# A change to a kernel

A Trainium2 kernel in raw Bass. Each change is traced through the code before it is run; then its result is given, and at the end why.

## The inputs

From the reference program:

~~~python
kernel_name = 'mk_adaln_ffn_d1_seqx_r4_ede8f9'
_drawn_inputs = setup_inputs
def setup_inputs(seed: int=0):
    np.random.seed(seed)
    _w = jnp.asarray
    def _rec_inputs():
        import jax
        import jax.numpy as jnp
        _rk = jax.random.key(seed)
        x = -0.000125 + 0.9999 * jax.random.normal(jax.random.fold_in(_rk, 1), (32, 256, 256), jnp.float32)
        _lenS = 256 - jax.random.randint(jax.random.fold_in(_rk, 7), (32,), 0, max(1, 256 // 4) + 1, jnp.int32)
        _lenS2 = 256 - jax.random.randint(jax.random.fold_in(_rk, 8), (32,), 0, max(1, 256 // 4) + 1, jnp.int32)
        cond_1024 = 0.00513981 + 1.0024 * jax.random.normal(jax.random.fold_in(_rk, 11), (32, 256), jnp.float32)
        return (x, cond_1024)
    x, cond_1024 = _rec_inputs()
    def _L0_cond_setup():
        import jax, jax.numpy as jnp
        import numpy as np
        IN_FEATURES = 256
        OUT_FEATURES = 256
        BATCH = 32
        SEQ = 256
        EPS = 1e-08
        key = jax.random.key(seed)
        k1, k2, k3 = jax.random.split(key, 3)
        Efou = jax.random.normal(k1, (BATCH, SEQ, IN_FEATURES), dtype=jnp.float32)
        y = jax.random.normal(k2, (BATCH, IN_FEATURES), dtype=jnp.float32)
        weight = jax.random.normal(k3, (IN_FEATURES, OUT_FEATURES), dtype=jnp.float32)
        return {'Efou': Efou, 'y': y, 'weight': weight}
    _L0_cond_all = _L0_cond_setup()
    _L0_cond_in = {k: v for k, v in _L0_cond_all.items() if k in ('weight',)}
    del _L0_cond_all
    def _L0_ffn_setup():
        import jax, jax.numpy as jnp
        import numpy as np
        B, S, D = (4, 512, 256)
        EXP = 4
        H = EXP * D
        E = 8
        TOP_K = 2
        key = jax.random.key(seed)
        ks = jax.random.split(key, 8)
        scale1 = 1.0 / np.sqrt(D)
        scale2 = 1.0 / np.sqrt(H)
        x = jax.random.normal(ks[0], (B, S, D), dtype=jnp.float32)
        W1 = jax.random.uniform(ks[1], (E, D, H), jnp.float32, -scale1, scale1)
        b1 = jax.random.uniform(ks[2], (E, H), jnp.float32, -scale1, scale1)
        W2 = jax.random.uniform(ks[3], (E, H, D), jnp.float32, -scale2, scale2)
        b2 = jax.random.uniform(ks[4], (E, D), jnp.float32, -scale2, scale2)
        Wr = jax.random.uniform(ks[5], (D, E), jnp.float32, -scale1, scale1)
        br = jax.random.uniform(ks[6], (E,), jnp.float32, -scale1, scale1)
        return {'input_emb': x, 'W1': W1, 'b1': b1, 'W2': W2, 'b2': b2, 'Wr': Wr, 'br': br}
    _L0_ffn_all = _L0_ffn_setup()
    _L0_ffn_in = {k: v for k, v in _L0_ffn_all.items() if k in ('W1', 'b1', 'W2', 'b2', 'Wr', 'br')}
    del _L0_ffn_all
    return {'x': x, 'cond_1024': cond_1024, 'L0_cond_weight': _L0_cond_in['weight'], 'L0_ffn_W1': _L0_ffn_in['W1'], 'L0_ffn_b1': _L0_ffn_in['b1'], 'L0_ffn_W2': _L0_ffn_in['W2'], 'L0_ffn_b2': _L0_ffn_in['b2'], 'L0_ffn_Wr': _L0_ffn_in['Wr'], 'L0_ffn_br': _L0_ffn_in['br']}
def setup_inputs(seed=0):
    import zlib
    import numpy as np
    out = dict(_drawn_inputs(seed))
    spreads = {}
    factors = {'L0_ffn_b1': 5.447, 'L0_ffn_b2': 4.419}
    for name, (base, spread) in spreads.items():
        noise = np.random.default_rng([zlib.crc32(name.encode()), seed]).standard_normal(out[name].shape)
        drawn = base * np.exp(spread * noise) if base else spread * noise
        out[name] = jnp.asarray(drawn.astype(out[name].dtype))
    for name, factor in factors.items():
        out[name] = (out[name] * factor).astype(out[name].dtype)
    return out
~~~

## The kernel

This version passes the check below. Parts that the changes do not touch are left out, as marked.

~~~python
import concourse.bass as bass
from concourse import mybir
from contextlib import ExitStack
def bass_adaln_moe_ffn(
    nc: bass.Bass,
    x: bass.AP,
    xT: bass.AP,
    condT: bass.AP,
    w: bass.AP,
    wT: bass.AP,
    wr: bass.AP,
    br: bass.AP,
# ... lines 13 to 17 left out
):
# ... lines 19 to 25 left out
    ds = bass.ds
    P = 128
    T, D = x.shape
    DC = D // P
    B = condT.shape[2]
    S = T // B
    ST = S // P
    NT = T // P
    E = br.shape[0]
    HC = b1.shape[2]
    NQ = experts.shape[1]
    CQ = HC // NQ
    QW = experts.shape[3]
    W1Q = DC * CQ * P
    TOPK = 2
    Q = (out.shape[0] - T) // P
    TB = Q * P
    UNITS = TOPK * T // P
    QB = 2
    TBT = QB * P
# ... lines 46 to 48 left out
    NSC = Q * NA + QB * (MAXB - NA)
# ... lines 50 to 55 left out
    LAG = 2
    LAG_WIDE = 3
    NHP = 3
    NHX = 4
    HP = 2
# ... lines 61 to 71 left out
    GT = U * ST
    NG = NT // GT
    HT = NT // 2
# ... lines 75 to 78 left out
    TG = P // JW
    NTG = NT // TG
    HG = NTG // 2
# ... lines 82 to 89 left out
    HPT = 3
# ... lines 91 to 102 left out
    with ctx:
        def sb(name, shape, dt, stack=ctx):
            return stack.enter_context(nc.sbuf_tensor(name, shape, dt))
        def sem(name):
            return ctx.enter_context(nc.semaphore(name))
# ... lines 108 to 117 left out
        b1_all = sb("b1_all", [P, E, HC], f32)
# ... lines 119 to 128 left out
        raw = [sb(f"raw{k}", [P, QW], f32) for k in range(NQ)]
# ... lines 130 to 132 left out
        w_parts = [sb(f"w_parts{k}", [P, 2, QW], f32r) for k in range(NQ // 2)]
# ... lines 134 to 158 left out
        before = sb("before", [P, P], bf16)
# ... lines 160 to 189 left out
        began = sb("began", [P, NQ], f32)
# ... lines 191 to 226 left out
        w_parts += [sb(f"w_parts{k}", [P, 2, QW], f32r, stage_b) for k in range(NQ // 2, NQ)]
        w_hi = [parts[:, 0, :] for parts in w_parts]
        w_lo = [parts[:, 1, :] for parts in w_parts]
        h = [sb(f"h{i}", [P, TB], f32, stage_b) for i in range(NHP)]
        h_hi = [sb(f"h_hi{i}", [P, TB], f32r, stage_b) for i in range(NHX)]
        h_lo = [sb(f"h_lo{i}", [P, TB], f32r, stage_b) for i in range(NHX)]
        z_hi = sb("z_hi", [P, DC, TB], f32r, stage_b)
        z_lo = sb("z_lo", [P, DC, TB], f32r, stage_b)
# ... lines 235 to 246 left out
        def x_slot(j):
            if j % NXS < U // XG:
                return x_buf[:, j % NXS]
            return raw[2 + j % NXS - U // XG][:].rearrange("p (c s) -> p c s", c=DC)
        psum = ctx.enter_context(nc.psum_tensor("psum", [P, 8, 512], f32))
        bank = [psum[:, i, :] for i in range(8)]
# ... lines 253 to 279 left out
        h_ps = [bank[i] for i in range(HPT)]
        y_ps = [bank[NHP + q] for q in range(Q)]
        zt_ps = [bank[NHP + Q + c] for c in range(DC)]
        zt_last = [bank[NHP - 1 + c][:, 0:P] for c in range(DC)]
# ... lines 284 to 330 left out
        s_away = sem("s_away")
        s_rowhot = sem("s_rowhot")
        s_rowhot2 = sem("s_rowhot2")
        s_expert_bias = sem("s_expert_bias")
        s_part = sem("s_part")
        s_psb = sem("s_psb")
        s_tab = sem("s_tab")
        s_dec = sem("s_dec")
        s_early = sem("s_early")
        s_blocks = sem("s_blocks")
        s_idx_early = sem("s_idx_early")
        s_idx = sem("s_idx")
        s_raw = [sem(f"s_raw{k}") for k in range(NQ)]
        s_whi = sem("s_whi")
        s_wlo = sem("s_wlo")
        s_idxg = sem("s_idxg")
        s_idxp = sem("s_idxp")
        s_get = sem("s_get")
        s_first = [sem(f"s_first{q}") for q in range(Q)]
        s_hhi_act = sem("s_hhi_act")
        s_put = sem("s_put")
        s_zt = sem("s_zt")
        s_zhi = sem("s_zhi")
        s_zlo = sem("s_zlo")
        s_zt_part = sem("s_zt_part")
        s_zhi_part = sem("s_zhi_part")
        s_zlo_part = sem("s_zlo_part")
        s_rnext = sem("s_rnext")
        s_rcur = sem("s_rcur")
        s_b2r = sem("s_b2r")
        s_h1 = sem("s_h1")
        s_relu = sem("s_relu")
        s_hhi = sem("s_hhi")
        s_hlo = sem("s_hlo")
        s_h2 = sem("s_h2")
        s_rows_done = sem("s_rows_done")
# ... lines 367 to 372 stand in the diff
        N_BIAS = 2
        N_EARLY = 2
        N_BLOCKS = 5
        def back(c, n=NHP):
            return n if c >= n else c + 1 + (HC - 1 - c) % n
        def tiles_of(b, tail):
            return QB * b + MOVED if tail else Q * b
        def by_tile(a):
            return a.rearrange("p e n -> p n e")
        def last_of(eng):
            eng.wait_ge(s_blocks, N_BLOCKS)
            return eng.value_load(n_blocks[0:1, 1:2], min_val=NB_MIN - 1 - NA, max_val=MAXB - 1 - NA) + NA
        def row_hot_at(g):
            if g < HG:
                return early_row_hot[g][:]
            return row_hot[(LATE_DVE + LATE_ACT).index(g)][:]
        def is_early(b):
            return isinstance(b, int) and b < N1
        def row_of(b):
            return z_row[b % 2] if is_early(b) else z_row[0]
        def y_at(b):
            if isinstance(b, int) and b == NA - 1:
                return y_other
            return y[b % 2] if isinstance(b, int) and b < N1 - 1 else y[0]
        def rows_here(eng, b, tail=False):
            if tail:
                eng.wait_ge(s_get, b * (16 * QB) + 16 * (QB + MOVED - QB))
            elif isinstance(b, int) and b == 0:
                for q in range(Q):
                    eng.wait_ge(s_first[q], 16)
            else:
                eng.wait_ge(s_get, b * (16 * Q))
        def act_hi(b, c, tail=False):
            if tail:
                return c in TAIL_HI
            return isinstance(b, int) and b < N1 - 1 and c in ACT_HI
        def two_sums(b, tail):
            return not tail and not (isinstance(b, int) and b < N1 - 1)
        def hhi_act(b, c, tail):
            if tail:
                return b * len(TAIL_HI) + (N1 - 1) * len(ACT_HI) - NA * len(TAIL_HI) + TAIL_HI.index(c) + 1
            return b * len(ACT_HI) + ACT_HI.index(c) + 1
        def expert_of(eng, b):
# ... lines 416 to 420 left out
            return eng.value_load(block_expert[0:1, ds(b, 1)], min_val=0, max_val=E - 1)
        def segment_of(eng, b):
            if is_early(b):
                return eng.value_load(early_expert[0:1, b:b + 1], min_val=0, max_val=E - 1)
            return eng.value_load(block_segment[0:1, ds(b, 1)], min_val=0, max_val=NSEG - 1)
        block = ctx.enter_context(nc.Block())
        @block.sync
        def _(sp):
# ... lines 429 to 439 left out
            def store_z(g):
                sp.wait_ge(s_pick, (g + 1) * N_PICK)
                sp.dma_start(z_rows[ds(g * GT * P, GT * P), :].rearrange("(n p) z -> p n z", p=P),
                             z_of_group[g]).then_inc(s_zst[g], 16)
            def load_weights(e, k):
                sp.dma_start(raw[k][:], experts[e, k]).then_inc(s_raw[k], 16)
# ... lines 446 to 479 left out
            sp.dma_start(b1_all[:], b1).then_inc(s_expert_bias, 16)
# ... lines 481 to 491 left out
            for g in range(1, NSEG):
# ... lines 493 to 495 left out
                for k in range(NQ):
                    sp.wait_ge(s_raw[k], g * 16)
                    sp.wait_ge(s_wlo, b * NQ + k + 1)
# ... lines 499 to 501 left out
            for k in range(NQ):
                sp.wait_ge(s_raw[k], NSEG * 16)
        @block.gpsimd
        def _(pool):
# ... lines 506 to 535 left out
            def x_lo_of(b):
                pool.wait_ge(s_xhi, b + 1)
                pool.tensor_tensor(out=x_lo[b % NX][:], in0=x_s[b % NS][:], in1=x_hi[b % NX][:].bitcast(f32),
                                   op=ALU.subtract).then_inc(s_xlo, 1)
# ... lines 540 to 573 left out
            def gather(b, tail=False):
                tiles = QB if tail else Q
                pool.tensor_copy(idx_get[:, 0:tiles], idx_all[:, ds(tiles_of(b, tail), tiles)]).then_inc(s_idxg, 1)
# ... lines 577 to 596 left out
            def scatter_add(b, tail=False):
                tiles = QB if tail else Q
                pool.tensor_copy(idx_put[:, 0:tiles], idx_all[:, ds(tiles_of(b, tail), tiles)]).then_inc(s_idxp, 1)
# ... lines 600 to 648 left out
            pool.tensor_copy(idx_last[:, 0:QB], idx_all[:, ds(tiles_of(last, True), QB)]).then_inc(s_idx_last, 1)
# ... lines 650 to 656 left out
        def _(act):
# ... lines 658 to 695 left out
            def aways(n, r, g, half):
                if half == 0 and n >= 1:
                    act.wait_ge(s_rowhot2, n)
                for t in range(half * TG // 2, (half + 1) * TG // 2):
                    for k in range(TOPK):
                        act.activation(away[:, t, k, :], iota_row[:], ACT.Abs,
                                       bias=neg_row[:, k, (g - r * HG) * TG + t:(g - r * HG) * TG + t + 1]
                                       ).then_inc(s_away, 1)
            def row_hot_of(n):
                act.wait_ge(s_part, HG)
                act.wait_ge(s_away, (n + 1) * TG * TOPK)
                act.activation(row_hot_at(LATE_ACT[n]), away[:], ACT.Relu, bias=ones[:, 0:1],
# ... lines 708 to 715 left out
            def col_of_of(r, o, a):
                act.wait_ge(s_column, 2 * r + o + 1)
                tiles = slice(0, NT if r else HT)
                act.activation(col_of[:, tiles, a, :, o], by_tile(column[o][:, :, tiles]), ACT.Copy,
                               bias=float(o)).then_inc(s_colof, 1)
            def weights_hi(b, k, seg, fresh):
                act.wait_ge(s_raw[k], seg * 16 + 16)
                if not fresh:
                    act.wait_ge(s_h2, (b - 1) * HC + (k + 1) * CQ)
                act.activation(w_hi[k][:], raw[k][:], ACT.Copy).then_inc(s_whi, 1)
            def z_hi_of(b, fresh, width=TB):
                act.wait_ge(s_zt, b + 1)
                if not fresh:
                    act.wait_ge(s_h1, b * HC)
                for c in range(DC):
                    act.activation(z_hi[:, c, 0:width], zt_ps[c][:, 0:width], ACT.Copy).then_inc(s_zhi, 1)
            COPIES = ((0, 4), (0, 6), (1, 0), (1, 4))
            def copy_x(i):
                rows = T // INIT
                act.dma_start(out[ds(i * rows, rows), :], x[ds(i * rows, rows), :]).then_inc(s_init[i * 2 // INIT], 16)
            def second_half(b, c):
# ... lines 737 to 743 left out
                if (b, c) in ((3, 6), (5, 0)):
                    g = 2 if b == 3 else 3
                    act.wait_ge(s_latepick, N_PICK)
                    act.dma_start(z_rows[ds(g * GT * P, GT * P), :].rearrange("(n p) z -> p n z", p=P),
                                  z_of_group[g]).then_inc(s_zst[g], 16)
                if (b, c) == (5, 6):
                    act.wait_ge(s_negrow, 2)
                    aways(0, 1, LATE_ACT[0], 0)
                if (b, c) == (5, 7):
                    aways(0, 1, LATE_ACT[0], 1)
                if b in (6, 7) and c == 4:
                    hot_scaled(1, b - 6)
                if (b, c) == (6, 3):
                    row_hot_of(0)
                if (b, c) == (6, 6):
                    aways(1, 1, LATE_ACT[1], 0)
                if (b, c) == (6, 7):
                    aways(1, 1, LATE_ACT[1], 1)
                if (b, c) == (7, 3):
                    row_hot_of(1)
                if (b, c) == (7, 6):
                    aways(2, 1, LATE_ACT[2], 0)
                if (b, c) == (7, 7):
                    aways(2, 1, LATE_ACT[2], 1)
                if (b, c) == (8, 3):
                    row_hot_of(2)
                if b in (8, 9) and c == 4:
                    for g in range(BG):
                        partial_of(HG + (b - 8) * BG + g)
                if b == 9 and c in (6, 7):
                    col_of_of(1, 0, c - 6)
                if b == 10 and c in (3, 4):
                    col_of_of(1, 1, c - 3)
            def block_of_act(b, fresh, tail=False, final=False, known=None):
                wide = tail or is_early(b)
                width, n_h = (TBT, HPT) if tail else (TB, HP)
                if known is None:
                    e = expert_of(act, b)
                    seg = segment_of(act, b)
                    if not final:
# ... lines 784 to 790 stand in the diff
                    if act_hi(b, c, tail):
                        act.wait_ge(s_h2, b * HC + c + 1 - NHX)
                        act.activation(h_hi[c % NHX][:, 0:width], h_ps[c % n_h][:, 0:width], ACT.Relu,
                                       bias=b1_all[:, ds(e, 1), c]).then_inc(s_hhi_act, 1)
                    act.activation(h[c % NHP][:, 0:width], h_ps[c % n_h][:, 0:width], ACT.Relu,
                                   bias=b1_all[:, ds(e, 1), c]).then_inc(s_relu, 1)
                    if c == 0 and isinstance(b, int) and b < N1:
                        weights_hi(b, 2, seg, fresh)
                    if c == 1 and tail:
                        weights_hi(b, 3, seg, fresh)
                    if c == (2 if tail else 1):
                        act.wait_ge(s_rcur, b + 1)
                        for q in range(QB if tail else Q):
                            act.activation(b2_r[:, q, :], b2_all[:, ds(e, 1), :].rearrange("p a d -> p (a d)"),
                                           ACT.Copy, scale=r_cur[:, q:q + 1]).then_inc(s_b2r, 1)
                    if c == 2 and not tail:
                        weights_hi(b, 3, seg, fresh)
                    if c == (5 if wide else 4) and not final:
                        weights_hi(b + 1, 0, seg_next, False)
                    if c == 5 and not wide:
# ... lines 811 to 818 stand in the diff
                if not (isinstance(b, int) and b < N1 - 1):
                    weights_hi(b + 1, 2, seg_next, False)
            for b in range(HB, HB + NS - 1):
                act.wait_ge(s_zps, b - NS + 1)
                x_s_of(b)
            for b in range(HB, B - NZ):
                z_copy(b)
                if b in AT_SCALED:
                    hot_scaled(0, AT_SCALED.index(b))
                if b == AT_PARTS:
                    for g in range(BG):
                        partial_of(g)
                if b == AT_COLUMN:
                    break
                act.wait_ge(s_zps, b)
                x_s_of(b + NS - 1)
                if b == HB:
                    exps(1)
            for a in range(2):
                col_of_of(0, 0, a)
            for g in range(BG, HG):
                partial_of(g)
            x_s_of(B - 1)
            act.wait_ge(s_early, N_EARLY)
            seg_first = segment_of(act, 0)
            weights_hi(0, 0, seg_first, True)
            weights_hi(0, 1, seg_first, True)
            z_copy(B - 3)
            z_copy(B - 2)
            seg_second = segment_of(act, 1)
            act.wait_ge(s_bias, N_BIAS * 16)
            act.wait_ge(s_expert_bias, 2 * 16)
            act.wait_ge(s_zt_part, 1)
            for c in range(DC):
                act.activation(z_hi[:, c, 0:FIRST_ROWS], zt_ps[c][:, 0:FIRST_ROWS], ACT.Copy).then_inc(s_zhi_part, 1)
            act.wait_ge(s_zt, 1)
            for c in range(DC):
                act.activation(z_hi[:, c, FIRST_ROWS:TB], zt_last[c], ACT.Copy).then_inc(s_zhi, 1)
# ... lines 857 to 866 left out
        def _(dve):
# ... lines 868 to 877 left out
            def w_m_lo(u):
                for c in range(DC):
                    dve.tensor_tensor(out=w_m[u][:, 1, c, 0:D], in0=w_sb[:, c, :],
                                      in1=w_m[u][:, 0, c, 0:D].bitcast(f32), op=ALU.subtract).then_inc(s_w, 1)
# ... lines 882 to 905 left out
            for c in range(DC):
# ... lines 907 to 909 left out
                dve.tensor_tensor(out=m_all[:, 1, c, :], in0=m_ps[c][:, 0:HB * E],
                                  in1=m_all[:, 0, c, :].bitcast(f32), op=ALU.subtract).then_inc(s_w, 1)
# ... lines 912 to 928 left out
            def pick_step(n, g):
                if g < 2:
                    width, tiles, zs = GT, slice(g * GT, (g + 1) * GT), z_of_group[g]
                    tie, rest, prefer_g = tie_ps, rest_ps, prefer_ps
                    counted, base = s_pick, g * N_PICK
                else:
                    width, tiles, zs = HT, slice(HT, NT), z_all[:]
                    tie, rest = tie_late[:], rest_late[:]
                    counted, base = s_latepick, 0
                logit_g, expo_g = logit[:, 0:width], expo[:, 0:width]
# ... lines 939 to 941 left out
                prefer_all = prefer[:].unsqueeze(1).to_broadcast([P, width, E])
                def over_e(a):
                    return a[:, 0:width].unsqueeze(2).to_broadcast([P, width, E])
                if n == 1:
# ... lines 946 to 951 left out
                    bias = bias_ps if g < 2 else br_rep[:].unsqueeze(1).to_broadcast([P, width, E])
                    ins = dve.tensor_tensor(out=rest, in0=scores, in1=bias, op=ALU.add)
                else:
                    dve.wait_ge(counted, base + n - 1)
                if n == 2:
                    ins = dve.tensor_reduce(top[:, 0:width], rest, AX.X, ALU.max)
                if n == 3:
                    ins = dve.tensor_tensor(out=logit_g, in0=rest, in1=over_e(top), op=ALU.subtract)
# ... lines 960 to 963 left out
                if n == 5:
                    ins = dve.tensor_reduce(best[:, 0:width], tie, AX.X, ALU.max)
# ... lines 966 to 970 left out
                if n == 8:
                    ins = dve.tensor_reduce(top2[:, 0:width], rest, AX.X, ALU.max)
# ... lines 973 to 976 left out
                if n == 11:
                    ins = dve.tensor_reduce(best2[:, 0:width], rest, AX.X, ALU.max)
# ... lines 979 to 987 left out
                if n == 15:
                    ins = dve.tensor_reduce(total2[:, 0:width], rest, AX.X, ALU.add)
                if n == 16:
                    ins = dve.reciprocal(inv2[:, 0:width], total2[:, 0:width])
# ... lines 992 to 1002 left out
            def position(n, r):
# ... lines 1004 to 1013 left out
                if n == 2:
                    signal(dve.tensor_tensor(out=ahead[:] if r else ahead_ps, in0=incl[r][:], in1=total_ps,
                                             op=ALU.subtract), s_place)
# ... lines 1017 to 1032 left out
                if n == 9:
                    dve.scalar_tensor_tensor(out=neg_row[:], in0=over[:, 0], scalar=float(P), in1=place[:],
                                             op0=ALU.mult, op1=ALU.subtract).then_inc(s_negrow, 1)
# ... lines 1036 to 1055 left out
            def full_blocks(n):
# ... lines 1057 to 1068 left out
                if n == 5:
                    signal(dve.tensor_tensor(out=full_from[:], in0=ends[:, 0:E], in1=full_ps, op=ALU.subtract), s_block)
# ... lines 1071 to 1078 left out
            def early_experts():
                for k in range(NQ):
                    dve.memset(began[:, k:k + 1], 0.0).then_inc(s_wlo, 1)
# ... lines 1082 to 1155 left out
            def second_half(n):
# ... lines 1157 to 1193 left out
                if n == 36:
                    last(s_block)
                    dve.tensor_tensor(out=late_e[:], in0=nb_e[:], in1=full_e[:], op=ALU.subtract).then_inc(s_block, 1)
# ... lines 1197 to 1207 left out
                if n == 37:
                    last(s_block)
                    dve.tensor_tensor_scan(given_to[:], ones[:, 0:E], give[:], 0.0, ALU.mult, ALU.add).then_inc(s_block, 1)
                    signal(dve.tensor_tensor(out=late_e[:], in0=late_e[:], in1=give[:], op=ALU.subtract), s_block)
# ... lines 1212 to 1228 left out
                if n == 39:
                    last(s_block)
                    signal(dve.tensor_tensor(out=late_e[:], in0=ends[:, E:2 * E], in1=ends[:, E - 1:2 * E - 1],
                                             op=ALU.subtract), s_block)
# ... lines 1233 to 1236 left out
                    dve.tensor_tensor(out=jump[:], in0=ends[:, E - 1:2 * E - 1], in1=ends[:, 0:E],
                                      op=ALU.subtract).then_inc(s_block, 1)
# ... lines 1239 to 1245 left out
                if n == 40:
# ... lines 1247 to 1256 left out
                    signal(dve.scalar_tensor_tensor(out=begin[:], in0=ends[:, 2 * E - 1:NSEG - 1], scalar=float(QB), in1=whole_q[:],
                                                    op0=ALU.mult, op1=ALU.subtract), s_block)
# ... lines 1259 to 1262 left out
                    signal(dve.scalar_tensor_tensor(out=jump_tail[:], in0=jump_tail[:], scalar=float(MOVED), in1=jump[:],
                                                    op0=ALU.add, op1=ALU.subtract), s_block)
# ... lines 1265 to 1289 left out
                    last(s_block)
                    dve.tensor_scalar(block_segment[:], ended[:], float(NSEG - 1), None, ALU.min).then_inc(s_blocks, 1)
                    dve.wait_ge(s_blocks, 4)
                    dve.tensor_single_scalar(block_expert[:], block_segment[:], E - 1, op=ALU.bitwise_and).then_inc(s_blocks, 1)
                if n == 56:
                    dve.wait_ge(s_colps, 2)
                    step(dve.tensor_copy(col_j[:], col_ps[:]), s_colj)
                if 57 <= n <= 60:
                    some = slice((n - 57) * BG, (n - 56) * BG)
                    dve.tensor_tensor(out=col_hot[:, some, :],
                                      in0=iota_col[:].unsqueeze(1).to_broadcast([P, BG, NSC]),
                                      in1=col_j[:, some].unsqueeze(2).to_broadcast([P, BG, NSC]),
                                      op=ALU.is_equal).then_inc(s_colhot, 1)
                if n == 61:
                    dve.wait_ge(s_tab, 2)
                    signal(dve.scalar_tensor_tensor(out=free_id[:], in0=table_ps, scalar=0.0, in1=spare[:, 0:NSC],
                                                    op0=ALU.is_equal, op1=ALU.mult), s_block)
                if n == 62:
                    last(s_block)
                    dve.scalar_tensor_tensor(out=idx_all[:, 0:NSC], in0=free_id[:], scalar=-1.0, in1=table_ps,
                                             op0=ALU.add, op1=ALU.add).then_inc(s_idx, 1)
                    dve.tensor_scalar(idx_all[:, NSC:NSC + Q], spare[:, NSC:NSC + Q], -1.0, None, ALU.add).then_inc(s_idx, 1)
            TURN = ({2: (1, 2), 4: (3,), 5: (4, 5)},
                    {2: (6, 7, 8), 4: (9, 10), 5: (11, 12)},
                    {2: (13,), 4: (14, 15), 5: (16, 17)},
                    {2: (18, 19), 4: (20, 21), 5: (22, 23)},
                    {2: (24, 25, 26), 4: (27,), 5: (28,), 6: (29,)},
                    {2: (30,), 4: (34, 35), 5: (31,)},
                    {2: (32,), 4: (33,), 5: (36, 37)},
                    {2: (38,), 4: (39,), 5: (40,)},
                    {2: (41, 42), 4: (43,), 5: (44, 45)},
                    {2: (46, 47), 4: (48,), 5: (49, 50)},
                    {2: (51,), 4: (52,), 5: (53,), 6: (54,)},
                    {2: (56, 57), 4: (58,), 5: (59, 60)},
                    {2: (61, 62)})
            def weights_lo(b, k):
# ... lines 1326 to 1331 stand in the diff
                    dve.tensor_tensor(out=z_lo[:, c, 0:width], in0=zt_ps[c][:, 0:width], in1=z_hi[:, c, 0:width].bitcast(f32),
                                      op=ALU.subtract).then_inc(s_zlo, 1)
            def take_weights(b, fresh, tail=False, known=None):
                tiles = QB if tail else Q
                e = expert_of(dve, b) if known is None else known
                rows_here(dve, b, tail)
                if not fresh:
                    dve.wait_ge(s_rcur, b)
                dve.tensor_copy(r_next[:, 0:tiles],
                                row_of(b)[:, 0:tiles, ds(e + D, 1)].rearrange("p q a -> p (q a)")).then_inc(s_rnext, 1)
            def y_of(b, counted=s_y, tail=False):
                tiles = QB if tail else Q
                dve.wait_ge(s_b2r, tiles_of(b + 1, tail))
                if tail and isinstance(b, int) and b == NA:
                    dve.wait_ge(s_put, NA * (16 * Q))
                elif tail:
                    dve.wait_ge(s_put, b * (16 * QB) + 16 * (Q + MOVED))
                else:
                    dve.wait_ge(s_put, (b if isinstance(b, int) and b < N1 - 1 else b + 1) * (16 * Q))
                def low_sum(q):
                    dve.scalar_tensor_tensor(out=b2_r[:, q, :], in0=y_ps[q][:, D:2 * D], scalar=r_cur[:, q:q + 1],
                                             in1=b2_r[:, q, :], op0=ALU.mult, op1=ALU.add).then_inc(s_low_sum, 1)
                def whole_sum(q):
                    dve.scalar_tensor_tensor(out=y_at(b)[:, q, :], in0=y_ps[q][:, 0:D], scalar=r_cur[:, q:q + 1],
                                             in1=b2_r[:, q, :], op0=ALU.mult, op1=ALU.add).then_inc(counted, 1)
                two = two_sums(b, tail)
                for q in range(tiles):
                    if q < tiles - 1:
                        dve.wait_ge(s_rows_done, b * (tiles - 1) + q + 1 + (NA * (Q - QB) if tail else 0))
                    else:
                        dve.wait_ge(s_h2, (b + 1) * HC)
                    if not two:
                        whole_sum(q)
                        continue
                    low_sum(q)
                    if q >= 1:
                        dve.wait_ge(s_low_sum, (b - N1 + 1) * Q + q)
                        whole_sum(q - 1)
                if two:
                    dve.wait_ge(s_low_sum, (b - N1 + 2) * Q)
                    whole_sum(tiles - 1)
            def weights_of_block(b, fresh, tail=False):
                dve.wait_ge(s_rnext, b + 1)
                if not fresh:
                    dve.wait_ge(s_y, tiles_of(b, tail))
                dve.tensor_copy(r_cur[:], r_next[:]).then_inc(s_rcur, 1)
            def block_of_dve(b, fresh, tail=False, final=False):
                width = TBT if tail else TB
                wide = tail or is_early(b)
                after_tail = tail and not (isinstance(b, int) and b == NA)
                if after_tail:
                    given = sum(c in TAIL_HI for c in (HC - 2, HC - 1))
                else:
                    given = sum(act_hi(b - 1, c) for c in (HC - 2, HC - 1)) if isinstance(b, int) and b >= 1 else 0
                if not fresh:
                    y_of(b - 1, s_y, after_tail)
# ... lines 1388 to 1393 stand in the diff
                    if act_hi(b, c, tail):
                        dve.wait_ge(s_hhi_act, hhi_act(b, c, tail))
                        given += 1
                    else:
                        dve.tensor_copy(h_hi[i][:, 0:width], h[c % NHP][:, 0:width]).then_inc(s_hhi, 1 + given)
                        given = 0
# ... lines 1400 to 1408 stand in the diff
                    if c == (6 if wide else 4) and not final:
                        weights_lo(b + 1, 0)
                    if c == 5 and not wide:
                        weights_lo(b + 1, 1)
# ... lines 1413 to 1420 stand in the diff
            e_first = expert_of(dve, 0)
            dve.wait_ge(s_first[0], 16)
            weights_lo(0, 0)
            weights_lo(0, 1)
            for c in range(DC):
                dve.wait_ge(s_zhi_part, c + 1)
                dve.tensor_tensor(out=z_lo[:, c, 0:FIRST_ROWS], in0=zt_ps[c][:, 0:FIRST_ROWS],
                                  in1=z_hi[:, c, 0:FIRST_ROWS].bitcast(f32), op=ALU.subtract).then_inc(s_zlo_part, 1)
            for c in range(DC):
                dve.wait_ge(s_zhi, c + 1)
                dve.tensor_tensor(out=z_lo[:, c, FIRST_ROWS:TB], in0=zt_last[c],
                                  in1=z_hi[:, c, FIRST_ROWS:TB].bitcast(f32), op=ALU.subtract).then_inc(s_zlo, 1)
            take_weights(0, True, known=e_first)
            for b in range(N1):
                block_of_dve(b, b == 0)
            with dve.Fori(N1, NA) as b:
                block_of_dve(b, False)
            block_of_dve(NA, False, True)
            block_of_dve(NA + 1, False, True)
            last_block = last_of(dve)
            with dve.Fori(NA + 2, last_block) as b:
                block_of_dve(b, False, True)
            block_of_dve(last_block, False, True, True)
            y_of(last_block, s_y_last, True)
            dve.wait_ge(s_put, last_block * (16 * QB) + 16 * (Q + MOVED + QB))
            dve.tensor_copy(r_cur[:], r_next[:]).then_inc(s_rcur, 1)
        @block.tensor
        def _(pe):
            pe.wait_ge(s_ys, 3)
            for oc in range(DC):
                for c in range(DC):
                    ins = pe.matmul(d_ps[:, oc * B:(oc + 1) * B], w2_sb[:, c, oc * P:(oc + 1) * P], ys2[:, c, :],
                                    start=(c == 0), stop=(c == DC - 1))
            ins.then_inc(s_sum, 1)
            pe.wait_ge(s_const, N_CONST)
            pe.wait_ge(s_d, 5)
# ... lines 1457 to 1530 left out
            def table(r):
                groups, width = (NTG, NSC) if r else (HG, NSC1)
                pe.wait_ge(s_colhot, 1 + 4 * r)
                for g in range(groups):
                    pe.wait_ge(s_psb, g + 1)
                    ins = pe.matmul(table_ps[:, 0:width], partial[:, g * P:(g + 1) * P], (col_hot if r else col_hot_early)[:, g, :],
# ... lines 1537 to 1554 left out
            pe.wait_ge(s_whi, 1)
# ... lines 1556 to 1561 left out
                    for g in range(HG, HG + BG):
                        parts(1, g)
                if (b, c) == (8, 6):
                    for g in range(HG + BG, NTG):
                        parts(1, g)
                if (b, c) == (10, 6):
                    pe.wait_ge(s_psb, NTG)
                    columns(1)
                if (b, c) == (11, 7):
                    table(1)
            def transpose_tile(b, q, c):
                return pe.transpose(zt_ps[c][:, q * P:(q + 1) * P].bitcast(f32r),
                                    row_of(b)[:, q, c * P:(c + 1) * P].bitcast(f32r), ident_r[:])
            def transpose_z(b, tail=False):
                rows_here(pe, b, tail)
                for c in range(DC):
                    for q in range(QB if tail else Q):
                        ins = transpose_tile(b, q, c)
                ins.then_inc(s_zt, 1)
            def w1(part, c, dc):
                o = dc * CQ * P + (c % CQ) * P
                return part[c // CQ][:, o:o + P]
            def w2(part, c):
                o = W1Q + (c % CQ) * D
                return part[c // CQ][:, o:o + D]
            def first_product(b, c, fresh, tail):
                width, n_h = (TBT, HPT) if tail else (TB, HP)
                if c % CQ == 0:
                    pe.wait_ge(s_wlo, (b + 1) * NQ + c // CQ + 1)
                if not (fresh and c < HP):
                    pe.wait_ge(s_relu, b * HC + c + 1 - (back(c, HPT) if tail else HP))
                hp = h_ps[c % n_h][:, 0:width]
                for dc in range(DC):
                    if c == 0:
                        pe.wait_ge(s_zlo, b * DC + dc + 1)
                    pe.matmul(hp, w1(w_hi, c, dc), z_hi[:, dc, 0:width], start=(dc == 0), stop=False)
# ... lines 1598 to 1603 stand in the diff
                yp = y_ps[q][:, 0:D]
                if two:
                    o = W1Q + (c % CQ) * D
                    both = y_ps[q][:, 0:2 * D].rearrange("p (k d) -> p k d", k=2)
                    if c == 0:
                        pe.matmul(both, hi, w_parts[c // CQ][:, :, o:o + D], start=True, stop=False)
                        return pe.matmul(yp, lo, w2(w_hi, c), start=False, stop=False)
                    pe.matmul(yp, lo, w2(w_hi, c), start=False, stop=False)
                    return pe.matmul(both, hi, w_parts[c // CQ][:, :, o:o + D], start=False, stop=(c == HC - 1))
                pe.matmul(yp, hi, w2(w_hi, c), start=(c == 0), stop=False)
                pe.matmul(yp, hi, w2(w_lo, c), start=False, stop=False)
                return pe.matmul(yp, lo, w2(w_hi, c), start=False, stop=(c == HC - 1))
            def second_product(b, c, fresh, tail):
                tiles = QB if tail else Q
                pe.wait_ge(s_hlo, b * HC + c + 1)
                if c == 0 and fresh:
                    pe.wait_ge(s_zcopy, B - HB)
                if c == 0 and not fresh:
                    pe.wait_ge(s_y, tiles_of(b, tail))
                for q in range(tiles):
                    ins = rows_of_product(c, q, two_sums(b, tail))
                    if c == HC - 1 and q < tiles - 1:
                        ins.then_inc(s_rows_done, 1)
                ins.then_inc(s_h2, 1)
# ... lines 1628 to 1634 stand in the diff
                        elif c == HC - 1:
                            ins.then_inc(s_rows_done, 1)
            def block_of_pe(b, fresh, tail=False, final=False, at_rows=4):
                lag = LAG_WIDE if tail or is_early(b) else LAG
# ... lines 1639 to 1646 stand in the diff
                if final:
                    last_products(b, lag)
                    return
                for c in range(HC - lag, HC):
                    second_product(b, c, fresh, tail)
            pe.wait_ge(s_first[0], 16)
            project_plain(B - 1, range(1))
            pe.wait_ge(s_zcopy, B - HB - 1)
            for q in range(Q - 1):
                pe.wait_ge(s_first[q], 16)
                for c in range(DC):
                    ins = transpose_tile(0, q, c)
            ins.then_inc(s_zt_part, 1)
            pe.wait_ge(s_first[Q - 1], 16)
            for c in range(DC):
                ins = pe.transpose(zt_last[c].bitcast(f32r), row_of(0)[:, Q - 1, c * P:(c + 1) * P].bitcast(f32r),
                                   ident_r[:])
            ins.then_inc(s_zt, 1)
            project_plain(B - 1, range(1, ST))
            for b in range(N1):
                block_of_pe(b, b == 0)
            with pe.Fori(N1, NA) as b:
                block_of_pe(b, False)
            last = last_of(pe)
            block_of_pe(NA, False, True)
            block_of_pe(NA + 1, False, True, at_rows=6)
            with pe.Fori(NA + 2, last) as b:
                block_of_pe(b, False, True)
            block_of_pe(last, False, True, True)
def kernel(**inputs):
    import numpy as _np
    import concourse.bacc as _bacc
    from concourse import mybir as _mybir
    from concourse.bass_utils import run_bass_kernel_spmd as _run
    P = 128
    Q = 3
    a = {k: _np.asarray(v) for k, v in inputs.items()}
    x = a["x"]
    B, S, D = x.shape
    w = a["L0_cond_weight"]
    W1, W2 = a["L0_ffn_W1"], a["L0_ffn_W2"]
    E, _, H = W1.shape
    HC, DC, NQ = H // P, D // P, 4
    q1 = W1.reshape(E, DC, P, NQ, H // NQ).transpose(0, 3, 2, 1, 4).reshape(E, NQ, P, -1)
    q2 = W2.reshape(E, NQ, HC // NQ, P, D).transpose(0, 1, 3, 2, 4).reshape(E, NQ, P, -1)
    arrays = {
# ... lines 1693 to 1700 left out
        "b1": a["L0_ffn_b1"].reshape(E, HC, P).transpose(2, 0, 1),
        "b2": a["L0_ffn_b2"],
    }
    NT = B * S // P
# ... lines 1705 to 1716 left out
~~~

## The check

Each version is built for the chip and then run in the instruction-level simulator with its race detector on. The run must end, and the outputs must be finite and agree with the reference within bounds. A version can fail by a data race, a semaphore race, a deadlock, NaN or inf, wrong values, a read of memory that it has not written, or a refusal by the build. The simulator fills memory that was never written with NaN and refuses most reads of bytes that still belong to an earlier tile.

## Change 1, to the kernel above

~~~diff
--- before.py
+++ after.py
@@ -367,6 +367,11 @@
         s_low_sum = sem("s_low_sum")
         s_idx_last = sem("s_idx_last")
         s_y_last = sem("s_y_last")
+        s_wlo_first = sem("s_wlo_first")
+        s_h1_tile = sem("s_h1_tile")
+        s_hhi_tile = sem("s_hhi_tile")
+        s_relu_tile = sem("s_relu_tile")
+        s_hlo_tile = sem("s_hlo_tile")
         s_y = sem("s_y")
         N_CONST = 20
         N_FOLD = 2
@@ -784,7 +789,23 @@
                         seg_next = segment_of(act, b + 1)
                 else:
                     e, seg, seg_next = known
+                def first_tile_of_last(c):
+                    act.wait_ge(s_h1_tile, 1)
+                    act.wait_ge(s_hlo, b * HC + c + 1 - back(c))
+                    act.wait_ge(s_h2, b * HC + c + 1 - NHX)
+                    act.activation(h_hi[c % NHX][:, 0:P], h_ps[c % n_h][:, 0:P], ACT.Relu,
+                                   bias=b1_all[:, ds(e, 1), c]).then_inc(s_hhi_tile, 1)
+                    act.activation(h[c % NHP][:, 0:P], h_ps[c % n_h][:, 0:P], ACT.Relu,
+                                   bias=b1_all[:, ds(e, 1), c]).then_inc(s_relu_tile, 1)
+                    act.wait_ge(s_h1, b * HC + c + 1)
+                    act.activation(h_hi[c % NHX][:, P:width], h_ps[c % n_h][:, P:width], ACT.Relu,
+                                   bias=b1_all[:, ds(e, 1), c]).then_inc(s_hhi_act, 1)
+                    act.activation(h[c % NHP][:, P:width], h_ps[c % n_h][:, P:width], ACT.Relu,
+                                   bias=b1_all[:, ds(e, 1), c]).then_inc(s_relu, 1)
                 for c in range(HC):
+                    if final and c == HC - 1:
+                        first_tile_of_last(c)
+                        return
                     act.wait_ge(s_h1, b * HC + c + 1)
                     if not (fresh and c < NHP):
                         act.wait_ge(s_hlo, b * HC + c + 1 - back(c))
@@ -811,8 +832,6 @@
                         weights_hi(b + 1, 1, seg_next, False)
                     if is_early(b):
                         second_half(b, c)
-                if final:
-                    return
                 z_hi_of(b + 1, False, width)
                 if wide:
                     weights_hi(b + 1, 1, seg_next, False)
@@ -1326,6 +1345,13 @@
                 dve.wait_ge(s_whi, b * NQ + k + 1)
                 dve.tensor_tensor(out=w_lo[k][:], in0=raw[k][:], in1=w_hi[k][:].bitcast(f32),
                                   op=ALU.subtract).then_inc(s_wlo, 1)
+            def w1_lo(b, k):
+                dve.wait_ge(s_whi, b * NQ + k + 1)
+                dve.tensor_tensor(out=w_lo[k][:, 0:W1Q], in0=raw[k][:, 0:W1Q], in1=w_hi[k][:, 0:W1Q].bitcast(f32),
+                                  op=ALU.subtract).then_inc(s_wlo_first, 1)
+            def w2_lo(k):
+                dve.tensor_tensor(out=w_lo[k][:, W1Q:], in0=raw[k][:, W1Q:], in1=w_hi[k][:, W1Q:].bitcast(f32),
+                                  op=ALU.subtract).then_inc(s_wlo, 1)
             def z_lo_of(b, width=TB):
                 for c in range(DC):
                     dve.wait_ge(s_zhi, b * DC + c + 1)
@@ -1388,6 +1414,17 @@
                 weights_of_block(b, fresh, tail)
                 for c in range(HC):
                     i = c % NHX
+                    if final and c == HC - 1:
+                        dve.wait_ge(s_relu_tile, 1)
+                        dve.wait_ge(s_hhi_tile, 1)
+                        dve.wait_ge(s_h2, b * HC + c + 1 - NHX)
+                        dve.tensor_tensor(out=h_lo[i][:, 0:P], in0=h[c % NHP][:, 0:P], in1=h_hi[i][:, 0:P].bitcast(f32),
+                                          op=ALU.subtract).then_inc(s_hlo_tile, 1)
+                        dve.wait_ge(s_relu, b * HC + c + 1)
+                        dve.wait_ge(s_hhi_act, hhi_act(b, c, tail))
+                        dve.tensor_tensor(out=h_lo[i][:, P:width], in0=h[c % NHP][:, P:width],
+                                          in1=h_hi[i][:, P:width].bitcast(f32), op=ALU.subtract).then_inc(s_hlo, 1)
+                        return
                     dve.wait_ge(s_relu, b * HC + c + 1)
                     if not (fresh and c < NHX):
                         dve.wait_ge(s_h2, b * HC + c + 1 - NHX)
@@ -1400,9 +1437,13 @@
                         dve.wait_ge(s_hhi, b * HC + c + 1)
                     dve.tensor_tensor(out=h_lo[i][:, 0:width], in0=h[c % NHP][:, 0:width], in1=h_hi[i][:, 0:width].bitcast(f32),
                                       op=ALU.subtract).then_inc(s_hlo, 1)
-                    if c == (0 if tail else 1):
+                    if final and c in (0, 2):
+                        w1_lo(b, 2 + c // 2)
+                    elif final and c in (1, 3):
+                        w2_lo(2 + c // 2)
+                    if c == (0 if tail else 1) and not final:
                         weights_lo(b, 2)
-                    if c == (2 if tail else 3):
+                    if c == (2 if tail else 3) and not final:
                         weights_lo(b, 3)
                     if c == (4 if fresh else 3) and not final:
                         take_weights(b + 1, False, tail)
@@ -1413,8 +1454,6 @@
                     if isinstance(b, int) and b < len(TURN):
                         for n in TURN[b].get(c, ()):
                             second_half(n)
-                if final:
-                    return
                 z_lo_of(b + 1, width)
                 if wide:
                     weights_lo(b + 1, 1)
@@ -1598,6 +1637,24 @@
                     pe.matmul(hp, w1(w_hi, c, dc), z_lo[:, dc, 0:width], start=False, stop=False)
                     ins = pe.matmul(hp, w1(w_lo, c, dc), z_hi[:, dc, 0:width], start=False, stop=(dc == DC - 1))
                 ins.then_inc(s_h1, 1)
+            def first_product_of_last(b, c):
+                if c // CQ >= 2 and c % CQ == 0:
+                    pe.wait_ge(s_wlo_first, c // CQ - 1)
+                elif c % CQ == 0:
+                    pe.wait_ge(s_wlo, (b + 1) * NQ + c // CQ + 1)
+                pe.wait_ge(s_relu, b * HC + c + 1 - back(c, HPT))
+                by_tiles = ((0, P), (P, TBT)) if c == HC - 1 else ((0, TBT),)
+                for lo, hi in by_tiles:
+                    hp = h_ps[c % HPT][:, lo:hi]
+                    for dc in range(DC):
+                        if c == 0:
+                            pe.wait_ge(s_zlo, b * DC + dc + 1)
+                        pe.matmul(hp, w1(w_hi, c, dc), z_hi[:, dc, lo:hi], start=(dc == 0), stop=False)
+                        pe.matmul(hp, w1(w_hi, c, dc), z_lo[:, dc, lo:hi], start=False, stop=False)
+                        ins = pe.matmul(hp, w1(w_lo, c, dc), z_hi[:, dc, lo:hi], start=False, stop=(dc == DC - 1))
+                    if hi < TBT:
+                        ins.then_inc(s_h1_tile, 1)
+                ins.then_inc(s_h1, 1)
             def rows_of_product(c, q, two=False):
                 hi = h_hi[c % NHX][:, q * P:(q + 1) * P]
                 lo = h_lo[c % NHX][:, q * P:(q + 1) * P]
@@ -1628,7 +1685,12 @@
             def last_products(b, lag):
                 for q in range(QB):
                     for c in range(HC - lag, HC):
-                        pe.wait_ge(s_hlo, b * HC + c + 1)
+                        if c % CQ == 0:
+                            pe.wait_ge(s_wlo, (b + 1) * NQ + c // CQ + 1)
+                        if q == 0 and c == HC - 1:
+                            pe.wait_ge(s_hlo_tile, 1)
+                        else:
+                            pe.wait_ge(s_hlo, b * HC + c + 1)
                         ins = rows_of_product(c, q)
                         if q == QB - 1:
                             ins.then_inc(s_h2, 1)
@@ -1639,8 +1701,13 @@
                 for c in range(HC):
                     if c == (4 if fresh else at_rows if tail else 2) and not final:
                         transpose_z(b + 1, tail)
-                    first_product(b, c, fresh, tail)
+                    if final:
+                        first_product_of_last(b, c)
+                    else:
+                        first_product(b, c, fresh, tail)
                     if c >= lag:
+                        if final and c - lag == 4:
+                            pe.wait_ge(s_wlo, (b + 1) * NQ + 3)
                         second_product(b, c - lag, fresh, tail)
                     if is_early(b):
                         second_half(b, c)
~~~

### Trace

1. The diff, in order.
 - New semaphores `s_wlo_first`, `s_h1_tile`, `s_hhi_tile`, `s_relu_tile`, `s_hlo_tile`.
 - ACT: `first_tile_of_last(c)` handles chunk 7 of the final block in two column halves of `h_ps`, `h_hi` and `h`. The old final return is replaced by a return inside the loop.
 - DVE: `w1_lo` and `w2_lo` split the low weights of quarters 2 and 3. Chunk 7 writes `h_lo` in two halves, and the final return moves.
 - PE: `first_product_of_last` splits chunk 7 over columns 0:128 and 128:256. `last_products` waits on `s_hlo_tile` for its first tile and gains `s_wlo` waits. `block_of_pe` selects the new functions and adds a wait before second product 4.

2. Constants. `b1` is `[P, E, 8]`, so HC=8; NQ=4 and CQ=2. In the tail, width=TBT=256, HPT=3, NHP=3, NHX=4 and the lag is 3. Chunk 7 uses `h_ps[7 % 3]`, which is bank 1, with `h[1]` and `h_hi[3]`.

3. Are the split low weights ready in time? DVE runs `w1_lo(b, 2)` at c=0, `w2_lo(2)` at c=1, `w1_lo(b, 3)` at c=2 and `w2_lo(3)` at c=3. PE at c=4 waits for `s_wlo_first` >= 1 and at c=6 for >= 2, which matches. Quarters 0 and 1 keep `(b + 1) * NQ + c // CQ + 1`, giving +1 and +2.
 `s_wlo` then reaches +3 after `w2_lo(2)` and +4 after `w2_lo(3)`. Second product 4 is issued at c=7, behind the wait for +3. Second product 5 is in `last_products` and uses the same quarter. Product 6 meets `c % CQ == 0` and waits for +4. Every reader of the W2 half has its wait.

4. Could `w1_lo` overwrite bytes still being read? It waits for `s_whi`, and `weights_hi` with `fresh` false waits for `s_h2` at `(b - 1) * HC + (k + 1) * CQ`, so the previous block's use of quarter k is over. `w2_lo` follows on the same engine and writes disjoint columns; its `s_whi` was already awaited. This closes.

5. Can the new waits form a cycle? PE c=4 needs `w1_lo(2)`, which DVE issues after chunk 0's `h_lo`. PE c=6 needs `w1_lo(3)`, after chunk 2's `h_lo`. These depend only on first products 0 and 2. `w2_lo(3)` follows chunk 3. PE issues first product 3 before it needs +3 or +4. No cycle appears.

6. Counts for chunk 7. ACT waits for `s_h1_tile` 1, `s_hlo` at b*8+5 (chunk 4, the earlier owner of `h[1]`) and `s_h2` at b*8+4 (second product 3, which PE issues at c=6, before first product 7). PE waits for `s_relu` at b*8+5, so chunk 4 has left bank 1. DVE waits for both tile semaphores and then raises `s_hlo_tile` to 1. Each tile semaphore has exactly one increment in the kernel, since only the final block enters these paths.

7. `hhi_act(b, c, tail)` needs 7 in TAIL_HI; the line that defines TAIL_HI is left out, so nothing is held against the change there. The second half makes the single `s_hhi_act` increment for the chunk. `s_relu`, `s_hlo` and `s_h1` also rise once each.

8. `last_products`, q=0: products 5 and 6 wait for b*8+6 and b*8+7; product 7 waits for `s_hlo_tile` and reads columns 0:128 of `h_hi[3]` and `h_lo[3]`. ACT and DVE meanwhile write columns 128:256 of the same SBUF tensors (ACT `h_hi[3]`, DVE `h_lo[3]`), which are disjoint bytes. With q=1, product 7 waits for b*8+8. `s_rows_done` and the three `s_h2` increments still arrive for `y_of(last_block, ...)`. This closes.

9. Accumulation bits in bank 1. The second half starts with `start=(dc == 0)`, which clears the bits of the whole bank. The Trainium skill's PSUM page says bits are cleared and data is kept. The first half's six matmuls are finished in program order by then, so no sum is lost and the values would be right.

10. Who else touches bank 1 while the second half runs? PE issues the six matmuls of columns 0:128, and the last carries `ins.then_inc(s_h1_tile, 1)`. Without any wait it goes on to six matmuls with `hp = h_ps[c % HPT][:, 128:256]`, again bank 1, partitions 0:128. Only the last of these increments `s_h1`.
 ACT has `act.wait_ge(s_h1_tile, 1)` followed by two waits that step 6 shows concern earlier chunks. It then issues `act.activation(h_hi[c % NHX][:, 0:P], h_ps[c % n_h][:, 0:P], ...)` and a second activation on the same columns. The wait for `s_h1` comes after both.

11. Does anything order those ACT reads against the second group of PE writes? From ACT to PE, the signals are `s_hhi_tile` and `s_relu_tile`, consumed by DVE, whose `s_hlo_tile` PE awaits only in `last_products`, after the writes. From PE to ACT, `s_h1` is awaited only after the reads. Neither direction has an edge. Different columns do not help: the Trainium skill's PSUM page states that a TensorE write and a ScalarE read in one bank and quadrant collide even at disjoint columns, and that guarding must be by bank and quadrant. Both accesses span all four quadrants of bank 1.

12. Is the overlap real in time? PE has its second six matmuls queued directly behind the first six, with no wait between, so they run just as `s_h1_tile` releases ACT. ACT's other waits concern chunk 4 and second product 3; the latter is earlier on PE's own queue. The first block's split, by contrast, places its last tile in `zt_last`, made of other banks than `zt_ps`, so that ACT's reads stay apart from PE's writes. Chunk 7 has no such separation.

13. Weighing. Weight splits, semaphore counts, buffer reuse and accumulation bits close. One fault stands: ACT reads bank 1 while PE writes it, unordered on every schedule. The forecast is a data race in the form of a PSUM bank conflict; the remaining uncertainty is whether the detector works by bank or by byte, since by byte the halves are disjoint.

Verdict before the run: it fails with a data race (chance of passing: 14 in 100).

### Result

The version failed with a data race.

~~~text
PsumBankConflict: PSUM bank conflict (core 0): Activation READ(psum) and the earlier PE WRITE(psum) both use PSUM bank 1, partitions 0-31, and nothing orders them: the earlier instruction is PE instruction #5522 and engine Activation is only synchronized with PE instructions through #5516.
Prior Instruction I-9911 :  PE Matmult out=[dt.float32@psum_set+640:[[4096, 128], [1, 128]]] in=[dt.float32r@z_hi_set+512:[[768, 128], [1, 128]], dt.float32r@w_parts3_set+1408:[[2048, 128], [1, 128]]] start_tensor_calc=False stop_tensor_calc=True tile_size=(128, 128) tile_position=(0, 0)  update:S[s_h1]++1
Current Instruction I-4299 : ACT Activation out=[dt.float32r@h_hi3_set:[[384, 128], [1, 128]]] in=[dt.float32@psum_set+512:[[4096, 128], [1, 128]], dt.float32@b1_all_set:R[Activation_tmp_4297][[64, 128], [8, 1]], 1, 0] func=ActivationFunctionType.Relu  update:S[s_hhi_tile]++1
~~~

## Trying a fix

Steps 10 and 11 found this. PE #5522, updating `s_h1`, is the sixth matmul after #5516, which signals `s_h1_tile`; its output psum_set+640 is bank 1, columns 128:256. ACT I-4299 reads psum_set+512 there. The second half needs another bank; `zt_ps[0]` is free.

~~~diff
--- before.py
+++ after.py
@@ -799,7 +799,7 @@
                                    bias=b1_all[:, ds(e, 1), c]).then_inc(s_relu_tile, 1)
                     act.wait_ge(s_h1, b * HC + c + 1)
-                    act.activation(h_hi[c % NHX][:, P:width], h_ps[c % n_h][:, P:width], ACT.Relu,
+                    act.activation(h_hi[c % NHX][:, P:width], zt_ps[0][:, P:width], ACT.Relu,
                                    bias=b1_all[:, ds(e, 1), c]).then_inc(s_hhi_act, 1)
-                    act.activation(h[c % NHP][:, P:width], h_ps[c % n_h][:, P:width], ACT.Relu,
+                    act.activation(h[c % NHP][:, P:width], zt_ps[0][:, P:width], ACT.Relu,
                                    bias=b1_all[:, ds(e, 1), c]).then_inc(s_relu, 1)
                 for c in range(HC):
@@ -1646,5 +1646,5 @@
                 by_tiles = ((0, P), (P, TBT)) if c == HC - 1 else ((0, TBT),)
                 for lo, hi in by_tiles:
-                    hp = h_ps[c % HPT][:, lo:hi]
+                    hp = (zt_ps[0] if lo else h_ps[c % HPT])[:, lo:hi]
                     for dc in range(DC):
                         if c == 0:
~~~

The second half goes to bank 6, so ACT can read bank 1 meanwhile. The final block makes no next transpose, and PE's `s_zlo` waits at chunk 0 follow ACT's and DVE's last reads of `zt_ps[0]`. ACT reads the new half only after `s_h1`. No count or allocation changes. The risk is a later fault in the split weights or tile semaphores that this conflict hid; their counts close on paper. Chance of passing: 88 in 100.

The patched version passed the check.

The run confirms that bank 6 for columns 128:256 clears the conflict and that no second fault shows in this check; the patched version was not run on a chip. The patch cures the fault: ACT still starts on `s_h1_tile`, and no wait is added. It gives up no part of the change, only bank 6's idleness in the final block. The printed code shows no other place to mend.

## Why change 1 failed

The deciding rule is that two engines' accesses to one bank and quadrant must be ordered, even at disjoint columns; the Trainium skill's PSUM page states it. Before the change, ACT read the chunk only after `act.wait_ge(s_h1, b * HC + c + 1)`, raised by the chunk's last matmul, and PE's `s_relu` wait kept it from rewriting a bank before ACT had read it.

A chip would be harmed too if the accesses overlap: the page measured `PSUM_COLLISION` for TensorE writes against ScalarE reads, with colliding reads mostly returning wrong data. This kernel on a chip: not run.

The trace in hindsight. The forecast was right, by the true cause; steps 10 and 11 decided it.

Step 5 says the low-weight steps "depend only on first products 0 and 2". `w1_lo` also waits on `s_whi`; for quarter 3 that comes from `weights_hi(b, 3, seg, fresh)` in ACT at c=1, which waits on `s_raw` and on the previous block's `s_h2`. Still no cycle follows, and the patched version, which leaves those lines alone, passed.

Step 7 rested on the left-out definition of TAIL_HI and said so. Step 13 doubted whether the detector works by bank or by byte. The message settles that: it reports a conflict by bank although the columns are disjoint.

To carry over. When one matmul chunk is split by columns so another engine can start on the first part, check which PSUM bank each part uses: a semaphore on the first part does not order the reader against the second part's writes in the same bank and quadrant.
